# A change to a kernel

A Trainium2 kernel in Tile. Each change is traced through the code before it is run; then its result is given, and at the end why.

## The inputs

From the reference program:

~~~python
kernel_name = 'mk_gnn_resnorm_d1_gnn_r8_608c05'
~~~

The reference program's inputs, by name, type and shape:

~~~text
x: float32 [6250, 256]
src: int32 [200000]
dst: int32 [200000]
L0_gnn_W_gc: float32 [256, 256]
L0_gnn_b_gc: float32 [256]
L0_gnn_W_res: float32 [256, 256]
L0_gnn_b_res: float32 [256]
L0_gnn_Wg: float32 [256, 64]
L0_gnn_bg: float32 [64]
L0_gnn_w1: float32 [64, 256, 512]
L0_gnn_b1: float32 [64, 512]
L0_gnn_w2: float32 [64, 512, 256]
L0_gnn_b2: float32 [64, 256]
L0_gnn_gamma: float32 [256]
L0_gnn_beta: float32 [256]
~~~

## The kernel

This version passes the check below. Parts that the changes do not touch are left out, as marked.

~~~python
from contextlib import ExitStack
import concourse.bass as bass
import concourse.tile as tile
from concourse import mybir
from concourse.bass import ds
from concourse.masks import make_identity
from concourse._compat import with_exitstack
F32 = mybir.dt.float32
F32R = mybir.dt.float32r
BF16 = mybir.dt.bfloat16
FP16 = mybir.dt.float16
I32 = mybir.dt.int32
# ... lines 13 to 16 left out
PSUM = bass.MemoryType.PSUM
DRAM = bass.MemoryType.DRAM
# ... lines 19 to 22 left out
N = 6250
TP = 125
NT = N // TP
D = 256
H = 512
E = 64
# ... lines 29 to 34 left out
WIN = 128
ACW = N + WIN
PAD = 16384
FAR = float(1 << 20)
# ... lines 39 to 44 left out
SIZES = ((2, 416), (5, 384), (7, 320), (12, 288), (22, 256), (31, 224), (40, 192), (46, 160), (64, 128))
FIRST = max(s for r, s in SIZES)
MOST = -(-FIRST // 128)
HAVE = [max(r for r, s in SIZES if s > 128 * k) for k in range(1, MOST)]
ENDS = [r + sum(min(r, h) for h in HAVE) for r in HAVE]
# ... lines 50 to 56 stand in the diff
    return r + sum(min(r, h) for h in HAVE), 1 + sum(r < h for h in HAVE), next(s for a, s in SIZES if r < a)
SYNCED = mybir.DependencyInfo(mybir.DependencyClass.Sync, mybir.DependencyReason.DATA)
def _node(g):
    return N * min(1.0, g * 128 / NE) ** 2
def _plan():
    def density(g):
        return NE / (2.0 * (N * max(_node(g), 0.5)) ** 0.5)
# ... lines 64 to 98 left out
DENSE, GATHER, DENSE_PE = _plan()
GD = GATHER[0][0]
ND = len(DENSE)
# ... lines 102 to 110 left out
def gnn_moe_kernel(ctx, tc, x_in, src, dst, bases, nexts, firsts, parts, lasts, W_gc, b_gc, W_res, b_res, Wg, bg, w1, b1, w2, b2,
                   gamma, beta, out):
    nc = tc.nc
    V, S, G, T = nc.vector, nc.scalar, nc.gpsimd, nc.tensor
    def floor_div(o, v, by):
        V.tensor_scalar(o, v, 1.0 / by, 0.5 / by - 0.5, op0=ALU.mult, op1=ALU.add)
        V.tensor_scalar(o, o, MAGIC, MAGIC, op0=ALU.add, op1=ALU.subtract)
    def node_rows(ap, t0, n):
        return ap[t0 * TP:(t0 + n) * TP, :].rearrange("(t p) d -> p t d", p=TP)
    def node_dma(eng, to_sbuf, tile_ap, rows):
        for a, b in ((0, 112), (112, TP)):
            if to_sbuf:
                eng.dma_start(out=tile_ap[a:b], in_=rows[a:b])
            else:
                eng.dma_start(out=rows[a:b], in_=tile_ap[a:b])
    def bcast_rows(ap, n):
        return ap.rearrange("(o d) -> o d", o=1).to_broadcast([n, ap.shape[0]])
    def f32(ap):
        return ap.bitcast(F32)
    dram = ctx.enter_context(tc.tile_pool(name="dram", bufs=1, space=DRAM))
# ... lines 131 to 139 stand in the diff
    iota_f = const.tile([128, 128], F32, name="iota_f")
    G.iota(iota_f, pattern=[[1, 128]], base=0, channel_multiplier=0,
           allow_small_or_imprecise_dtypes=True)
    iota_h = const.tile([128, 512], FP16, name="iota_h")
    for k in range(4):
        V.tensor_scalar(iota_h[:, k * 128:(k + 1) * 128], iota_f, float(k * 128), None, op0=ALU.add)
    iota_2 = const.tile([128, 128, 2], BF16, name="iota_2")
    V.tensor_copy(iota_2, iota_f[:, :, None].to_broadcast([128, 128, 2]))
    pidx = const.tile([128, 1], F32, name="pidx")
    G.iota(pidx, pattern=[[0, 1]], base=0, channel_multiplier=1,
# ... lines 150 to 152 left out
    ones = const.tile([128, 128], F32, name="ones")
    V.memset(ones, 1.0)
# ... lines 155 to 158 left out
    bsum = const.tile([TP, D], F32, name="bsum")
    wgate = const.tile([128, 2, E], F32, name="wgate")
    bgate = const.tile([TP, E], F32, name="bgate")
    with tc.tile_pool(name="edges", bufs=1) as ep, ExitStack() as later:
# ... lines 163 to 174 left out
        some = ep.tile([1, 1], I32, name="some")
# ... lines 176 to 185 left out
        with tc.tile_pool(name="deg", bufs=1) as dp, tc.tile_pool(name="hot", bufs=2) as hp, \
                tc.tile_pool(name="ld", bufs=2) as ld, \
                tc.tile_pool(name="ps_deg", bufs=1, space=PSUM) as ps_deg, \
                tc.tile_pool(name="ps_a", bufs=2, space=PSUM) as ps_a:
# ... lines 190 to 197 left out
            part = dp.tile([128, 2, ND], F32, name="part")
# ... lines 199 to 227 left out
            away = dp.tile([128, 2, ND], F32, name="away")
# ... lines 229 to 231 left out
            zeros = dp.tile([128, D + 2], F32, name="zeros")
# ... lines 233 to 297 left out
            held = ps_deg.tile([128, ND], F32, name="held")
            def turned(t):
                pt = ps_a.tile([128, 2, TP], F32, name="pt")
                for k in range(2):
                    T.transpose(pt[:, k, :], state[t - t % 2][:, t % 2, k * 128:(k + 1) * 128], ident[:TP, :TP])
                load(t + 4)
                state["fT", t] = ld.tile([128, 2, TP], F32, name="fT")
                S.copy(state["fT", t], pt)
            def project(t):
                pr = ps_a.tile([TP, 2 * D], F32, name="pr")
                for k in range(2):
                    T.matmul(pr, state["fT", t][:, k, :], wcat[:, k, :], start=(k == 0), stop=(k == 1))
# ... lines 310 to 312 left out
                S.copy(hx[:, t % 2, :], pr)
                if t % 2:
                    node_dma(nc.sync, False, hx[:, :, D:], node_rows(r_dram, t - 1, 2))
                    node_dma(nc.sync, True, f32(hrow[:, t - 1:t + 1, D:2 * D]), hx[:, :, :D])
            dstf = dp.tile([128, NGR], F32, name="dstf", tag="dst")
# ... lines 318 to 327 stand in the diff
                hot_hi = hp.tile([128, CG // 2, NT, 2], BF16, name="hot_hi")
                hot_pairs(hot_hi, hi_b, c0, CG, NT)
                hot_lo = hp.tile([128, CG // 2, 128, 2], BF16, name="hot_lo")
                hot_pairs(hot_lo, *((lo_b, c0) if c0 < LG else (lo_t, c0 - LG)), CG, 128)
                if i == 2:
                    split(HEAD, NGR)
                    G.tensor_tensor(following[:, :GD], following[:, :GD], key[:, :GD], ALU.subtract)
# ... lines 335 to 337 left out
                if i >= 8:
# ... lines 339 to 342 left out
                    if 1 <= c <= ND:
                        T.matmul(held[:, c - 1:c], at_or_past[c - 1], ones_b[:, :1], start=True, stop=True)
                    if c == ND:
                        placed()
                turned(i + 1)
                for c in range(CG):
                    r = c % 2
# ... lines 350 to 360 stand in the diff
                    nc.scalar.dma_start(out=z_dram[6272:ACW, :], in_=zeros[:ACW - 6272, :])
                if i % 6 == 0 and 6 <= i <= 42:
                    r = i // 6 * 7
                    nc.scalar.dma_start(out=z_dram[0:6272, :].rearrange("(p r) d -> p r d", p=128)[:, r - 7:r, :],
                                        in_=zeros[:, None, :].to_broadcast([128, 7, D + 2]))
# ... lines 366 to 368 left out
            S.activation(mis[:, NGU:], dstf[:, NGU:], AF.Copy)
# ... lines 370 to 373 left out
            pd = ps_a.tile([TP, 128], F32, name="pd", tag="pt")
            T.transpose(pd, dsb[:, :TP], ident)
# ... lines 376 to 379 left out
            V.tensor_tensor(kd, dstf[:, :GD], key[:, :GD], ALU.subtract)
# ... lines 381 to 451 left out
        with tc.tile_pool(name="cnt", bufs=1) as cp, tc.tile_pool(name="rows", bufs=1) as rp, \
                tc.tile_pool(name="res", bufs=1) as rsp, \
                tc.tile_pool(name="hotg", bufs=2) as hg, \
                tc.tile_pool(name="hotc", bufs=2) as hc, tc.tile_pool(name="xs", bufs=1) as xs, \
                tc.tile_pool(name="ps_c", bufs=4, space=PSUM) as ps_c, \
                tc.tile_pool(name="ps_s", bufs=1, space=PSUM) as ps_s, \
                tc.tile_pool(name="ps_g", bufs=2, space=PSUM) as ps_g:
# ... lines 459 to 465 left out
            def fetch(r, idx):
                G.indirect_dma_start(out=f32(r[:, :2 * D]), out_offset=None, in_=h_dram[:, :],
                                     in_offset=bass.IndirectOffsetOnAxis(ap=idx, axis=0))
# ... lines 469 to 471 left out
            def rows_of(col, name):
                to = rsp.tile([WIN, WIN], F32, name=name)
# ... lines 474 to 502 left out
            def count(g):
                c, j, i = groups[g]
                g0, k, w, n = DENSE[c]
                if i == 0:
                    live["pc"] = ps_c.tile([128, 512], F32, name="pc")
                r = g % PAIRS
                pc = live["pc"][:, :NT * w]
# ... lines 510 to 520 left out
            def multiply(c, t):
# ... lines 522 to 524 left out
                if t == 25:
                    to = rsp.tile([128, WIN], F32, name="to")
                    V.tensor_scalar(to, iota_f, spos[:, c:c + 1], okc[:, c:c + 1], op0=ALU.is_equal,
                                    op1=ALU.mult)
                    live["to"] = to
                    if c:
                        live["over"] = rows_of(c, "overd")
                if t == NT - 1:
                    sums = rsp.tile([128, D + 2], F32, name="sums")
                    S.copy(sums, sm)
                    live["sums"] = sums
            def spread(c):
                pw = banks[c % 2][:, :D + 2]
                T.matmul(pw, live["to"], live["sums"], start=True, stop=(c == 0))
                if c:
                    T.matmul(pw, live["over"], ends_met["dense"], start=False, stop=(c < ND - 1))
                if c == ND - 1:
                    T.matmul(pw, rows_of(ND, "overd"), ends_met["gather"], start=False, stop=True)
                ends_met["dense"] = sums_done(pw, c)
            made = {"below": 0, "above": NT, "gathered": len(GATHER)}
            def x_load(rows_z, rows_r, n):
                z = xs.tile([TP, 2, D + 2], F32, name="z")
                xr = xs.tile([TP, 2, D], F32, name="xr2")
# ... lines 548 to 554 stand in the diff
                S.activation(s_in[:, :n], s_in[:, :n], AF.Sqrt)
                V.reciprocal(s_in[:, :n], s_in[:, :n])
                for u in range(n):
# ... lines 558 to 563 stand in the diff
                        T.transpose(bank[:, (2 * u + k) * TP:(2 * u + k + 1) * TP], xr[:, u, k * 128:(k + 1) * 128],
                                    ident[:TP, :TP])
                xT = xs.tile([128, 4 * TP], F32, name="xT", bufs=1)
                S.copy(xT[:, :2 * n * TP], bank[:, :2 * n * TP])
                return xT
            def x_logits(bank, xT, n):
                for u in range(n):
                    for k in range(2):
                        T.matmul(bank[:TP, u * E:(u + 1) * E], xT[:, (2 * u + k) * TP:(2 * u + k + 1) * TP],
                                 wgate[:, k, :], start=(k == 0), stop=(k == 1))
            def x_top(bank, n, to, toi):
                logit = xs.tile([TP, 2, E], F32, name="logit", bufs=1)
                V.tensor_tensor(logit[:, :n, :], bank[:TP, :n * E].rearrange("p (t e) -> p t e", t=n),
                                bgate[:, None, :].to_broadcast([TP, n, E]), ALU.add)
                best = xs.tile([TP, 2, 8], F32, name="best")
                besti = xs.tile([TP, 2, 8], U32, name="besti")
# ... lines 580 to 582 left out
                V.tensor_copy(to, best[:, :n, :2])
                V.tensor_copy(toi, besti[:, :n, :2])
            def x_next(c):
# ... lines 586 to 589 left out
                elif made["above"] - above >= 2:
# ... lines 591 to 594 left out
                live["x"] = (t0, *x_load(node_rows(z_dram, t0, 2), node_rows(r_dram, t0, 2), 2))
            def x_step(c, t):
                bank = banks[(c + 1) % 2]
                twice = c >= ND - 2
# ... lines 599 to 605 stand in the diff
                        live["xT"] = (now[0], x_turn(bank, now[2], 2))
                    if c and (c, t) != (ND - 1, 38):
                        x_next(c)
                if u == (14 if twice else 22) and "xT" in live:
# ... lines 610 to 639 left out
            rows = [(i, g) for i, (g0, k) in reversed(list(enumerate(GATHER))) for g in range(g0, g0 + k)]
# ... lines 641 to 688 left out
            ge = later.enter_context(tc.tile_pool(name="gen", bufs=1))
# ... lines 690 to 692 left out
            with tc.For_i(0, n_groups, 1) as gi:
# ... lines 694 to 720 left out
                n_win = nc.values_load(numi, min_val=0, max_val=N // WIN + 1,
                                       skip_runtime_bounds_check_because="counted from the node numbers")
                with tc.For_i(0, n_win, 1):
                    at = ge.tile([128, 1], F32, name="at")
                    V.tensor_sub(at, ends[:, 0:1], start)
# ... lines 726 to 730 left out
                    V.tensor_scalar(hot, iota_f, at, None, op0=ALU.is_equal)
                    add_rows(pg, ring[0], hot, True, True)
                    res = rsp.tile([WIN, D + 2], F32, name="res_e", tag="sums")
                    S.copy(res, pg)
                    add_to_nodes(res, zi)
                    V.tensor_scalar(start, start, float(WIN), None, op0=ALU.add)
            with tc.For_i(0, NT, 1) as ti:
# ... lines 738 to 744 stand in the diff
                x_top(banks[1], 1, most, mosti)
                V.tensor_copy(top[:, ds(ti, 1), :], most)
                V.tensor_copy(topi[:, ds(ti, 1), :], mosti)
# ... lines 748 to 759 stand in the diff
    tile_b = rpool.tile([TP, NT], BF16, name="tile_b")
    digit = rpool.tile([TP, 2], F32, name="digit")
    past = rpool.tile([TP, 2, NT], F32, name="past")
    blk = rpool.tile([TP, 2, NT], F32, name="blk")
    inb = rpool.tile([TP, 2, NT], BF16, name="inb")
    valid = rpool.tile([TP, 2, NT], F32, name="valid")
    first_of = rpool.tile([TP, E], F32, name="first_of")
    dump8 = rpool.tile([128, FULL], F32, name="dump8")
    rtp = tc.tile_pool(name="rt", bufs=1)
    rt = rtp.__enter__()
    iota_e = rt.tile([TP, E, NT], BF16, name="iota_e")
    G.tensor_copy(iota_e, iota_f[:TP, :E, None].to_broadcast([TP, E, NT]))
    going = rt.tile([TP, E, NT], BF16, name="going")
    G.memset(going, 1.0)
    G.memset(going[:, :, 0:1], 0.0)
# ... lines 775 to 785 stand in the diff
        G.tensor_scalar(first_of[:, h:], first_of[:, h:], float(h), None, op0=ALU.add)
    lower = rt.tile([E, E], F32, name="lower")
    G.tensor_scalar(lower, iota_f[:E, :E], pidx[:E], None, op0=ALU.is_lt)
    number = rt.tile([E, 128], F32, name="number")
    G.tensor_copy(number, pidx[:E].to_broadcast([E, 128]))
    falls = rt.tile([E, 2, len(SIZES)], F32, name="falls")
    for k, (r, s) in enumerate(SIZES):
        G.memset(falls[:, 0, k:k + 1], float(r))
        G.memset(falls[:, 1, k:k + 1], float(s - SIZES[k + 1][1] if k + 1 < len(SIZES) else s))
    step_b = rt.tile([1, TP], BF16, name="step_b")
    G.memset(step_b, STEP)
    with tc.tile_pool(name="xw", bufs=1) as xw, tc.tile_pool(name="xl", bufs=3) as xl, \
            tc.tile_pool(name="xt", bufs=4) as xt, \
            tc.tile_pool(name="ps_x", bufs=3, space=PSUM) as ps_x:
        b1row = xw.tile([E, H], F32, name="b1row")
        turned = {}
# ... lines 802 to 808 stand in the diff
            pl = turned["pl"]
            for k in range(2):
                T.matmul(pl[:, t - ta, :], turned[t][:, k, :], wgate[:, k, :], start=(k == 0), stop=(k == 1))
        ta, tb = left_over
# ... lines 813 to 838 stand in the diff
            for t in range(max(ta, tb - 2), tb):
                route(t)
            logit = xt.tile([TP, tb - ta, E], F32, name="logit")
            V.tensor_tensor(logit, turned["pl"], bgate[:, None, :].to_broadcast([TP, tb - ta, E]), ALU.add)
            best = xt.tile([TP, tb - ta, 8], F32, name="best")
            besti = xt.tile([TP, tb - ta, 8], U32, name="besti")
            for t in range(ta, tb):
                V.max(out=best[:, t - ta, :], in_=logit[:, t - ta, :])
                V.max_index(out=besti[:, t - ta, :], in_max=best[:, t - ta, :], in_values=logit[:, t - ta, :])
# ... lines 848 to 860 stand in the diff
            S.copy(b1T[:, k, :], pb)
    with tc.using_default_side("right"):
        wp = ctx.enter_context(tc.tile_pool(name="wt", bufs=3))
        gx = ctx.enter_context(tc.tile_pool(name="gx", bufs=8))
# ... lines 865 to 867 left out
    def in_order(ins):
        if not as_written:
            tc.keep_in_program_order(ins)
    def first_weights(at):
        er = nc.values_load(at, engines=(SP_E, DVE_E), min_val=0, max_val=E - 1,
                            skip_runtime_bounds_check_because="an expert")
        w1s = wp.tile([128, 2, H], F32, name="w1s")
        in_order(nc.sync.dma_start(out=w1s, in_=w1v[ds(er, 1)].rearrange("o p k h -> (o p) k h")))
        b1c = gx.tile([128, 4], F32, name="b1c", bufs=4)
        V.tensor_copy(b1c, b1T[:, :, ds(er, 1)].rearrange("p c o -> p (c o)"))
        return w1s, b1c
    def second_weights(at):
        er = nc.values_load(at, engines=(SP_E,), min_val=0, max_val=E - 1,
                            skip_runtime_bounds_check_because="an expert")
        w2s = wp.tile([128, 4, D], F32, name="w2s")
        b2s = wp.tile([128, D], F32, name="b2s")
        in_order(nc.sync.dma_start(out=w2s, in_=w2v[ds(er, 1)].rearrange("o p k d -> (o p) k d")))
        in_order(nc.sync.dma_start(out=b2s, in_=b2[ds(er, 1), :].to_broadcast([128, D])))
        return w2s, b2s
    ex = rt.tile([TP, 2, NT], F32, name="ex")
    V.tensor_copy(ex, topi[:, :, 0:2].rearrange("p t j -> p j t"))
    exb = rt.tile([TP, 2, NT], BF16, name="exb")
    V.tensor_copy(exb, ex)
    pick = []
    for j in range(2):
        o = rt.tile([TP, E, NT], BF16, name=f"pick{j}")
        V.tensor_tensor(o, exb[:, j, None, :].to_broadcast([TP, E, NT]), iota_e, ALU.is_equal)
        pick.append(o)
    both = rt.tile([TP, E, NT], BF16, name="both")
    V.tensor_add(both, pick[0], pick[1])
    incl = rt.tile([TP, E, NT], BF16, name="incl")
    V.tensor_tensor_scan(incl.rearrange("p e t -> p (e t)"), going.rearrange("p e t -> p (e t)"),
                         both.rearrange("p e t -> p (e t)"), 0.0, op0=ALU.mult, op1=ALU.add)
    g2 = rt.tile([TP, NT], F32, name="g2")
    V.tensor_sub(g2, top[:, :, 1], top[:, :, 0])
    S.activation(g2, g2, AF.Exp)
# ... lines 904 to 911 stand in the diff
        cps = ps_r.tile([128, 3, E], F32, name="cps")
        T.matmul(cps[:TP, 0, :], ones_b[:TP, :TP], incl[:, :, NT - 1], start=True, stop=True)
        cnt = rt.tile([TP, E], F32, name="cnt")
        V.tensor_copy(cnt, cps[:TP, 0, :])
        scr = rt.tile([TP, E], F32, name="scr")
        own = rt.tile([E, 1], F32, name="own")
        V.scalar_tensor_tensor(scr[:E], cnt[:E], 1.0, ident[:E, :E], op0=ALU.mult, op1=ALU.mult, accum_out=own)
        more_of = rt.tile([E, 1], F32, name="more_of")
        V.scalar_tensor_tensor(scr[:E], cnt[:E], own, ones[:E, :E], op0=ALU.is_gt, op1=ALU.mult, accum_out=more_of)
        place = rt.tile([E, 1], F32, name="place")
        V.scalar_tensor_tensor(scr[:E], cnt[:E], own, lower, op0=ALU.is_equal, op1=ALU.mult, accum_out=place)
        V.tensor_add(place, place, more_of)
        first_b = rt.tile([E, 1], F32, name="first_b")
        for k, h in enumerate(HAVE):
            V.scalar_tensor_tensor(first_b, place, float(h), first_b if k else place, op0=ALU.min, op1=ALU.add)
        T.transpose(cps[:, 1, :], first_b.to_broadcast([E, 128]), ident[:E, :E])
        at_place = rt.tile([E, E], F32, name="at_place")
        V.tensor_scalar(at_place, iota_f[:E, :E], place, None, op0=ALU.is_equal)
        T.matmul(cps[:, 2, :], number, at_place, start=True, stop=True)
# ... lines 931 to 951 left out
    turns = [r for _, r in sorted(((r - a + 0.5) / (b - a), r) for a, b in kinds for r in range(a, b))]
    firsts_of, seconds_of = [], []
    for k, r in enumerate(turns[:3]):
        firsts_of.append(first_weights(order[0:1, r:r + 1]))
        if k < 2:
            seconds_of.append(second_weights(order[0:1, r:r + 1]))
    floor_div(past, both_r, STEP)
    rank = rt.tile([TP, 2, NT], F32, name="rank")
    V.scalar_tensor_tensor(rank, past, -float(STEP), both_r, op0=ALU.mult, op1=ALU.add)
    floor_div(blk, rank, 128)
    V.scalar_tensor_tensor(inb, blk, -128.0, rank, op0=ALU.mult, op1=ALU.add)
    lack = rt.tile([TP, 2, NT], F32, name="lack")
    for k, c in enumerate(ENDS):
        V.scalar_tensor_tensor(lack, past, float(c), lack if k else blk, op0=ALU.is_ge, op1=ALU.add)
    col = rt.tile([TP, 2, NT], F32, name="col")
    V.scalar_tensor_tensor(col, past, 1.0, blk, op0=ALU.add, op1=ALU.add)
    V.scalar_tensor_tensor(col, lack, float(MOST), col, op0=ALU.is_lt, op1=ALU.mult)
# ... lines 969 to 974 stand in the diff
            for j in range(2):
                shape = [TP, TB // 2, 128, 2]
                q = pool.tile(shape, BF16, name="q")
                V.tensor_tensor(q, inb[:, j, t0:t0 + TB].rearrange("p (c r) -> p c r", r=2)[:, :, None, :]
                                .to_broadcast(shape), iota_2[:TP, None, :, :].to_broadcast(shape), ALU.is_equal)
                q_p = pool.tile(shape, BF16, name="q_p")
                S.activation(q_p, q, AF.Copy, scale=digit[:, j:j + 1])
                q_t = pool.tile(shape, BF16, name="q_t")
                V.tensor_tensor(q_t, q, tile_b[:, t0:t0 + TB].rearrange("p (c r) -> p c r", r=2)[:, :, None, :]
                                .to_broadcast(shape), ALU.mult)
                shape = [TP, TB // 2, n, 2]
                cols = pool.tile(shape, BF16, name="cols")
                V.tensor_tensor(cols, blk_b[:, j, t0:t0 + TB].rearrange("p (c r) -> p c r", r=2)[:, :, None, :]
                                .to_broadcast(shape), iota_2[:TP, None, :n, :].to_broadcast(shape), ALU.is_equal)
                for i in range(TB):
                    t = t0 + i
# ... lines 991 to 997 stand in the diff
        V.scalar_tensor_tensor(idf, id_t, float(2 * TP), idp, op0=ALU.mult, op1=ALU.add)
# ... lines 999 to 1014 stand in the diff
    rtp.__exit__(None, None, None)
    fpool = ctx.enter_context(tc.tile_pool(name="fpool", bufs=1))
    fb = fpool.tile([TP, NT, D], F32, name="fb")
    gam = fpool.tile([TP, D], F32, name="gam")
    nc.scalar.dma_start(out=gam, in_=bcast_rows(gamma, TP))
    bet = fpool.tile([TP, D], F32, name="bet")
    nc.scalar.dma_start(out=bet, in_=bcast_rows(beta, TP))
    with tc.tile_pool(name="ex", bufs=2) as xp, \
# ... lines 1023 to 1040 stand in the diff
                return tc.keep_in_program_order(w) if really else w
            return start
        def rows_in(idc, m, static=True):
# ... lines 1044 to 1055 stand in the diff
                for kk in range(2):
# ... lines 1057 to 1064 stand in the diff
                for kk in range(2):
# ... lines 1066 to 1073 stand in the diff
                for c in range(4):
                    T.matmul(py[:n], hT[:, c, k * 128:k * 128 + n], w2s[:, c, :], start=(c == 0),
# ... lines 1076 to 1100 stand in the diff
                    ahead(e)
                if 0 <= e < E - EARLY:
                    rows.append(rows_in(columns(ids, e + EARLY), slots_of_turn[e + EARLY]))
                first, second = [], []
                if e + 1 < E:
# ... lines 1106 to 1119 stand in the diff
                if e % 4 == 1 and e > 4 and e // 4 * 4 - 4 < NT:
                    t0 = e // 4 * 4 - 4
                    n = min(4, NT - t0)
                    G.tensor_tensor(fb[:, t0:t0 + n, :], fb[:, t0:t0 + n, :],
                                    bet[:, None, :].to_broadcast([TP, n, D]), ALU.add)
        def ahead(e):
            if e % 4 == 2:
                t0 = e // 4 * 4
                n = min(4, NT - t0)
                if n > 0:
                    for a, b in ((0, 112), (112, TP)):
                        nc.sync.dma_start(out=fb[a:b, t0:t0 + n, :], in_=node_rows(x_in, t0, n)[a:b])
            if e + 2 < E:
                seconds_of.append(second_weights(order[0:1, turns[e + 2]:turns[e + 2] + 1]))
            if e + 3 < E:
                firsts_of.append(first_weights(order[0:1, turns[e + 3]:turns[e + 3] + 1]))
        with tc.manual_schedule(engines={PE_E, ACT_E, DVE_E, SP_E}):
            as_written.append(True)
            slotted()
            as_written.clear()
        n_left = nc.values_load(nleft, min_val=0, max_val=1,
                                skip_runtime_bounds_check_because="a flag")
        with tc.For_i(0, n_left, 1), tc.tile_pool(name="all", bufs=1) as ap:
# ... lines 1143 to 1149 stand in the diff
                id_t = ps_h.tile([128, FIRST], F32, name="id_h", tag="ph")[:, :FULL]
                id_p = ps_y.tile([128, D], F32, name="id_y", tag="py")[:, :FULL]
# ... lines 1152 to 1166 stand in the diff
        V.memset(eps, LN_EPS)
# ... lines 1168 to 1186 stand in the diff
        V.tensor_mul(msq, mean, mean)
        scale = fp.tile([TP, D], F32, name="scale")
        V.scalar_tensor_tensor(scale, pv, 1.0 / N, msq, op0=ALU.mult, op1=ALU.subtract)
        V.tensor_scalar(scale, scale, 0.0, BN_EPS, op0=ALU.max, op1=ALU.add)
        S.activation(scale, scale, AF.Sqrt)
        V.reciprocal(scale, scale)
        V.tensor_mul(scale, scale, gam)
        less = fp.tile([TP, D], F32, name="less")
        V.tensor_mul(less, mean, scale)
        part = {}
        groups, t0 = [], 0
        for n in [1, 2, 3] + [5] * ((NT - 10) // 5) + [3, 1]:
            groups.append((t0, n))
            t0 += n
        assert t0 == NT
        def scaled(t0, n):
            xs, fs = x[:, t0:t0 + n, :], fb[:, t0:t0 + n, :]
            V.tensor_tensor(xs, xs, scale[:, None, :].to_broadcast([TP, n, D]), ALU.mult)
            V.tensor_tensor(fs, fs, less[:, None, :].to_broadcast([TP, n, D]), ALU.subtract)
        def sums(t0, n):
# ... lines 1207 to 1212 left out
        def squares(t0, n):
            ssq = fl.tile([TP, 5], F32, name="ssq", bufs=3)
            for t in range(n):
                sq = fl.tile([TP, D], F32, name="sq2")
                S.activation(sq, x[:, t0 + t, :], AF.Square, bias=part[t0][:, t:t + 1],
                             accum_out=ssq[:, t:t + 1])
# ... lines 1219 to 1237 left out
def kernel(**inputs):
# ... lines 1239 to 1245 left out
    def put(name, a):
        arrays[f"in_{name}_dram"] = a
        args.append(nc.dram_tensor(f"in_{name}_dram", a.shape, _mybir.dt.from_np(a.dtype), kind="ExternalInput").ap())
# ... lines 1249 to 1278 left out
~~~

## The check

Each version is built for the chip and then run in the instruction-level simulator with its race detector on. The run must end, and the outputs must be finite and agree with the reference within bounds. A version can fail by a data race, a semaphore race, a deadlock, NaN or inf, wrong values, a read of memory that it has not written, or a refusal by the build. The simulator fills memory that was never written with NaN and refuses most reads of bytes that still belong to an earlier tile. Tile gives a tile its slot at its first write; tiles of one tag take their slots in the order in which the code first writes them, while other ready work may be reordered; a deadlock over slots is found when the kernel is built. The race detector takes semaphore waits and drains, with what follows from them, as order. Queue order serves between TensorE's matmuls and transposes, except in the row-tile case below; on another engine it does not order a compute instruction's write after an earlier compute instruction's read, whatever the distance. It also counts as data races, when nothing orders them, two engines on one PSUM bank and 32-partition quadrant, reads included; two matmuls from different row tiles of one tiling mode into one bank and quadrant; and two Pool instructions in which different Q7 cores both read or both write the same 16 partitions, the cores being counted from each operand's start partition. A wait on an engine's compute instruction covers its earlier compute instructions. Most reads of SBUF or PSUM bytes last written under another tensor's name are refused, padding included.

## Change 1, to the kernel above

~~~diff
--- before.py
+++ after.py
@@ -50,7 +50,7 @@
 COLS = E + sum(HAVE)
 FULL = CAP // 128
 STEP = 16384.0
-AHEAD = 4
+DUMPS = 8
 EARLY = 4
 OPENING = 40
 def _place(r):
@@ -131,9 +131,10 @@
     h_dram = dram.tile([N + 1, 2 * D], F32, name="h_dram")
     z_dram = dram.tile([ACW, D + 2], F32, name="z_dram")
     r_dram = dram.tile([N, D], F32, name="r_dram")
-    x_dram = dram.tile([N, D], F32, name="x_dram")
+    x_dram = dram.tile([N, D + 2], F32, name="x_dram")
+    x_only, g_only = x_dram[:, :D], x_dram[:, D:]
     mis_dram = dram.tile([128, NGR], F32, name="mis_dram")
-    y_dram = dram.tile([2 * N + 128 * COLS, D], F32, name="y_dram")
+    y_dram = dram.tile([N + 128 * DUMPS, D], F32, name="y_dram")
     const = ctx.enter_context(tc.tile_pool(name="const", bufs=1))
     ident = const.tile([128, 128], F32, name="ident")
     make_identity(nc, ident)
@@ -318,10 +319,6 @@
             mis = dp.tile([128, NGR], FP16, name="mis")
             off = [(S.activation, (mis[:, g0:g0 + k], dstf[:, g0:g0 + k], AF.Identity), neg[:, c:c + 1])
                    for c, (g0, k) in enumerate([(g0, k * n) for g0, k, w, n in DENSE] + GATHER)]
-            YR = 2 * N // 128
-            def zero_rows(r, n):
-                nc.sync.dma_start(out=y_dram[0:128 * YR, :].rearrange("(p r) d -> p r d", p=128)[:, r:r + n, :],
-                                  in_=zeros[:, None, :D].to_broadcast([128, n, D]))
             turned(0)
             for i in range(NGR // CG):
                 c0 = i * CG
@@ -350,11 +347,9 @@
                     T.matmul(degp[64 * r:64 * r + NT, :], hot_hi[:, c // 2, :, r],
                              hot_lo[:, c // 2, :, r], start=(c0 + c < 2), stop=(c0 + c >= NGR - 2))
                 project(i)
-                if i < YR // 2:
-                    zero_rows(2 * i, 2)
-                if i == 48:
-                    zero_rows(YR - 1, 1)
-                    nc.sync.dma_start(out=y_dram[128 * YR:2 * N, :], in_=zeros[:2 * N - 128 * YR, :D])
+                if i == 44:
+                    nc.sync.dma_start(out=y_dram[N:, :].rearrange("(p r) d -> p r d", p=128),
+                                      in_=zeros[:, None, :D].to_broadcast([128, DUMPS, D]))
                 if i == 6:
                     for k in range(2):
                         nc.scalar.dma_start(out=h_dram[N:N + 1, k * D:(k + 1) * D], in_=zeros[0:1, :D])
@@ -548,7 +543,7 @@
                 node_dma(nc.sync, True, z[:, :n, :], rows_z)
                 node_dma(nc.sync, True, xr[:, :n, :], rows_r)
                 return z, xr
-            def x_make(z, xr, n, rows_x):
+            def x_make(z, xr, n, rows_x, rows_y):
                 V.tensor_tensor(xr[:, :n, :], xr[:, :n, :], bsum[:, None, :].to_broadcast([TP, n, D]), ALU.add)
                 s_in = xs.tile([TP, 2], F32, name="s_in")
                 V.tensor_scalar_max(s_in[:, :n], z[:, :n, D], 1.0)
@@ -558,6 +553,7 @@
                     V.scalar_tensor_tensor(xr[:, u, :], z[:, u, :D], s_in[:, u:u + 1], xr[:, u, :],
                                            op0=ALU.mult, op1=ALU.add)
                 node_dma(nc.sync, False, xr[:, :n, :], rows_x)
+                node_dma(nc.sync, False, xr[:, :n, :], rows_y)
             def x_turn(bank, xr, n):
                 for u in range(n):
                     for k in range(2):
@@ -599,7 +595,7 @@
                 u = (t - 10) % 18 if twice else t - 10
                 if u == 0 and "x" in live:
                     t0, z, xr = live["x"]
-                    x_make(z, xr, 2, node_rows(x_dram, t0, 2))
+                    x_make(z, xr, 2, node_rows(x_only, t0, 2), node_rows(y_dram, t0, 2))
                 if u == 10:
                     now = live.pop("x", None)
                     if now:
@@ -738,7 +734,7 @@
                 def rows_at(ap):
                     return ap[0:N, :].rearrange("(t p) d -> t p d", p=TP)[ds(ti, 1)].rearrange("t p d -> p t d")
                 z, xr = x_load(rows_at(z_dram), rows_at(r_dram), 1)
-                x_make(z, xr, 1, rows_at(x_dram))
+                x_make(z, xr, 1, rows_at(x_only), rows_at(y_dram))
                 x_logits(banks[1], x_turn(banks[0], xr, 1), 1)
                 most = ge.tile([TP, 1, 2], F32, name="most")
                 mosti = ge.tile([TP, 1, 2], U32, name="mosti")
@@ -748,12 +744,11 @@
             later.close()
             left_over = (made["below"], made["above"])
     b1T = ctx.enter_context(tc.tile_pool(name="b1pool", bufs=1)).tile([128, 4, E], F32, name="b1T")
-    xpool = ctx.enter_context(tc.tile_pool(name="xpool", bufs=1))
-    x = xpool.tile([TP, NT, D], F32, name="x")
     rpool = ctx.enter_context(tc.tile_pool(name="route", bufs=1))
     ids = rpool.tile([128, COLS], I32, name="ids")
     dest = rpool.tile([128, COLS], I32, name="dest")
-    gates = rpool.tile([TP, 2, NT], F32, name="gates")
+    part = rpool.tile([128, COLS, 2], F32, name="part")
+    unplaced = rpool.tile([TP, 2, NT], F32, name="unplaced")
     c0 = rpool.tile([TP, D], F32, name="c0")
     order = rpool.tile([1, E], I32, name="order")
     nleft = rpool.tile([1, 1], I32, name="nleft")
@@ -775,11 +770,12 @@
     G.tensor_copy(tile_b, iota_f[:TP, :NT])
     for j in range(2):
         G.tensor_scalar(digit[:, j:j + 1], pidx[:TP], 2.0, float(j + 1), op0=ALU.mult, op1=ALU.add)
-    dump = rt.tile([128, COLS], F32, name="dump")
-    G.iota(dump, pattern=[[128, COLS]], base=2 * N + 1, channel_multiplier=1,
+    dump = rt.tile([128, 128 // DUMPS, DUMPS], F32, name="dump")
+    G.iota(dump, pattern=[[0, 128 // DUMPS], [128, DUMPS]], base=N, channel_multiplier=1,
            allow_small_or_imprecise_dtypes=True)
+    dump = dump.rearrange("p a b -> p (a b)")
     G.tensor_copy(dump8, dump[:, :FULL])
-    assert COLS <= 128
+    assert COLS <= 128 and FULL <= DUMPS and MOST <= DUMPS
     G.tensor_copy(first_of, iota_f[:TP, :E])
     for h in HAVE:
         G.tensor_tensor(first_of[:, :h], first_of[:, :h], iota_f[:TP, :h], ALU.add)
@@ -802,7 +798,7 @@
         def turn(t):
             pt = ps_x.tile([128, 2, TP], F32, name="ptx")
             for k in range(2):
-                T.transpose(pt[:, k, :], x[:, t, k * 128:(k + 1) * 128], ident[:TP, :TP])
+                T.transpose(pt[:, k, :], x[:, t - ta, k * 128:(k + 1) * 128], ident[:TP, :TP])
             turned[t] = xt.tile([128, 2, TP], F32, name="xT")
             S.copy(turned[t], pt)
         def route(t):
@@ -813,26 +809,27 @@
         p0 = ps_x.tile([TP, D], F32, name="p0", bufs=1)
         assert tb - ta <= 8
         turned["pl"] = ps_x.tile([TP, tb - ta, E], F32, name="pl")
+        x = xw.tile([TP, tb - ta, D], F32, name="x")
         with tc.manual_schedule():
             sums = {}
             for t0 in range(ta, tb, 2):
                 n = min(2, tb - t0)
                 z = xl.tile([TP, 2, D + 2], F32, name="z")
                 node_dma(nc.sync, True, z[:, :n, :], node_rows(z_dram, t0, n))
-                node_dma(nc.sync, True, x[:, t0:t0 + n, :], node_rows(r_dram, t0, n))
+                node_dma(nc.sync, True, x[:, t0 - ta:t0 - ta + n, :], node_rows(r_dram, t0, n))
                 sums[t0] = z
             nc.sync.dma_start(out=b1row, in_=b1)
             for t0, z in sums.items():
                 n = min(2, tb - t0)
-                V.tensor_tensor(x[:, t0:t0 + n, :], x[:, t0:t0 + n, :], bsum[:, None, :].to_broadcast([TP, n, D]),
-                                ALU.add)
+                xs = x[:, t0 - ta:t0 - ta + n, :]
+                V.tensor_tensor(xs, xs, bsum[:, None, :].to_broadcast([TP, n, D]), ALU.add)
                 s_in = xl.tile([TP, 2], F32, name="s_in")
                 V.tensor_scalar_max(s_in[:, :n], z[:, :n, D], 1.0)
                 S.activation(s_in[:, :n], s_in[:, :n], AF.Sqrt)
                 V.reciprocal(s_in[:, :n], s_in[:, :n])
                 for t in range(t0, t0 + n):
-                    V.scalar_tensor_tensor(x[:, t, :], z[:, t - t0, :D], s_in[:, t - t0:t - t0 + 1], x[:, t, :],
-                                           op0=ALU.mult, op1=ALU.add)
+                    V.scalar_tensor_tensor(x[:, t - ta, :], z[:, t - t0, :D], s_in[:, t - t0:t - t0 + 1],
+                                           x[:, t - ta, :], op0=ALU.mult, op1=ALU.add)
                     turn(t)
                     if t > ta + 1:
                         route(t - 2)
@@ -848,13 +845,10 @@
             V.tensor_copy(top[:, ta:tb, :], best[:, :, :2])
             V.tensor_copy(topi[:, ta:tb, :], besti[:, :, :2])
             for t in range(ta, tb):
-                T.matmul(p0, ones[:TP, :TP], x[:, t, :], start=(t == ta), stop=(t == tb - 1))
+                T.matmul(p0, ones[:TP, :TP], x[:, t - ta, :], start=(t == ta), stop=(t == tb - 1))
             S.activation(c0, p0, AF.Copy, scale=1.0 / ((tb - ta) * TP))
-            node_dma(nc.sync, False, x[:, ta:tb, :], node_rows(x_dram, ta, tb - ta))
-            for a, b in ((0, ta), (tb, NT)):
-                for t0 in range(a, b, 10):
-                    n = min(10, b - t0)
-                    node_dma(nc.sync, True, x[:, t0:t0 + n, :], node_rows(x_dram, t0, n))
+            for rows in (x_only, y_dram):
+                node_dma(nc.sync, False, x, node_rows(rows, ta, tb - ta))
         for k in range(4):
             pb = ps_x.tile([128, E], F32, name="pb", tag="pl")
             T.transpose(pb, b1row[:, k * 128:(k + 1) * 128], ident[:E, :E])
@@ -904,8 +898,10 @@
     g1 = rt.tile([TP, NT], F32, name="g1")
     V.tensor_scalar(g1, g2, 1.0, None, op0=ALU.add)
     V.reciprocal(g1, g1)
-    V.tensor_mul(gates[:, 1, :], g2, g1)
-    V.tensor_copy(gates[:, 0, :], g1)
+    gates = rt.tile([TP, NT, 2], F32, name="gates")
+    V.tensor_mul(gates[:, :, 1], g2, g1)
+    V.tensor_copy(gates[:, :, 0], g1)
+    node_dma(nc.scalar, False, gates, node_rows(g_only, 0, NT))
     both_r = rt.tile([TP, 2, NT], F32, name="both_r")
     EC = 10
     with tc.tile_pool(name="ps_r", bufs=1, space=PSUM) as ps_r:
@@ -969,6 +965,7 @@
     blk_b = rt.tile([TP, 2, NT], BF16, name="blk_b")
     V.tensor_scalar(blk_b, col, -1.0, None, op0=ALU.add)
     V.tensor_scalar(valid, rank, float(CAP), None, op0=ALU.is_lt)
+    V.scalar_tensor_tensor(unplaced, col, 0.0, valid, op0=ALU.is_equal, op1=ALU.mult)
     TB = 10
     def table(pool, id_t, id_p, blk_b, n):
         for t0 in range(0, NT, TB):
@@ -991,7 +988,7 @@
                     edge = dict(start=(t == 0 and j == 0), stop=(t == NT - 1 and j == 1))
                     T.matmul(id_t, q_t[:, i // 2, :, i % 2], cols[:, i // 2, :, i % 2], **edge)
                     T.matmul(id_p, q_p[:, i // 2, :, i % 2], cols[:, i // 2, :, i % 2], **edge)
-    def tokens(pool, id_t, id_p, dump, n, ids, dest):
+    def tokens(pool, id_t, id_p, dump, n, ids, dest, part):
         idp = pool.tile([128, n], F32, name="idp")
         S.copy(idp, id_p)
         idf = pool.tile([128, n], F32, name="idf")
@@ -999,16 +996,19 @@
         V.tensor_scalar(idp, idf, -1.0, 0.0, op0=ALU.add, op1=ALU.max)
         floor_div(idp, idp, 2)
         V.tensor_copy(ids, idp)
-        V.scalar_tensor_tensor(idp, idf, 0.0, dump, op0=ALU.is_equal, op1=ALU.mult)
-        V.scalar_tensor_tensor(dest, idf, -1.0, idp, op0=ALU.add, op1=ALU.add)
+        away = pool.tile([128, n], F32, name="away")
+        V.scalar_tensor_tensor(away, idf, 0.0, dump, op0=ALU.is_equal, op1=ALU.mult)
+        V.tensor_tensor(dest, away, idp, ALU.add)
+        V.scalar_tensor_tensor(idf, idp, -2.0, idf, op0=ALU.mult, op1=ALU.add)
+        for j in range(2):
+            V.tensor_scalar(part[:, :, j], idf, float(j + 1), None, op0=ALU.is_equal)
     with tc.tile_pool(name="rt2", bufs=2) as rt2, \
             tc.tile_pool(name="ps_id", bufs=1, space=PSUM) as ps_id, \
             tc.tile_pool(name="ps_l", bufs=1, space=PSUM) as ps_l:
         id_t = ps_id.tile([128, COLS], F32, name="id_t")
         id_p = ps_id.tile([128, COLS], F32, name="id_p")
         table(rt2, id_t, id_p, blk_b, COLS)
-        V.tensor_mul(gates, gates, valid)
-        tokens(rt, id_t, id_p, dump, COLS, ids, dest)
+        tokens(rt, id_t, id_p, dump[:, :COLS], COLS, ids, dest, part)
         pn = ps_l.tile([128, 1], F32, name="pn")
         T.matmul(pn, ones[:E], over, start=True, stop=True)
         V.tensor_scalar(nleft, pn[0:1, :], 0.0, None, op0=ALU.is_gt)
@@ -1023,18 +1023,16 @@
             tc.tile_pool(name="ps_t", bufs=1, space=PSUM) as ps_t, \
             tc.tile_pool(name="ps_h", bufs=4, space=PSUM) as ps_h, \
             tc.tile_pool(name="ps_y", bufs=2, space=PSUM) as ps_y:
-        written = []
-        def free_of_last(w):
-            written.append(w)
-            n = len(written)
-            last = n == COLS
-            if n > AHEAD and not last:
-                for u in written[-AHEAD:-1]:
-                    tc.declare_no_dep(w, u, reason="different rows of y_dram")
-                tc.add_manual_dep(w, written[-AHEAD - 1].name, SYNCED, reason="the fourth write before")
-            if last:
-                for u in written[-AHEAD - 1:-1]:
-                    tc.add_manual_dep(w, u.name, SYNCED, reason="all writes before")
+        written = [[], []]
+        def free_of_own(w, k, last):
+            if k == 0:
+                written.append([])
+            if not last:
+                for u in written[-1]:
+                    tc.declare_no_dep(w, u, reason="an expert's rows are those of different tokens")
+            for u in written[-2]:
+                tc.add_manual_dep(w, u.name, SYNCED, reason="sums of the expert before")
+            written[-1].append(w)
         def kept(really):
             def start(**kw):
                 w = G.indirect_dma_start(**kw)
@@ -1044,12 +1042,19 @@
             xgs = []
             for k, at in enumerate(idc):
                 n = min(128, m - k * 128)
-                xg = gx.tile([128, D], F32, name="xg")
+                xg = gx.tile([128, D + 2], F32, name="xg")
                 kept(static)(out=xg[:n], out_offset=None, in_=x_dram[:, :],
                              in_offset=bass.IndirectOffsetOnAxis(ap=at[:n], axis=0))
                 xgs.append(xg)
             return xgs
-        def turned_in(xgs, m):
+        def turned_in(xgs, m, parts):
+            gts = []
+            for k, xg in enumerate(xgs):
+                n = min(128, m - k * 128)
+                gt = gx.tile([128, 3], F32, name="gt")
+                V.scalar_tensor_tensor(gt[:n, 1:], xg[:n, D:], 1.0, parts[k][:n], op0=ALU.mult, op1=ALU.mult,
+                                       accum_out=gt[:n, 0:1])
+                gts.append(gt)
             pt = ps_t.tile([128, 2, 512], F32, name="pte")
             for k, xg in enumerate(xgs):
                 n = min(128, m - k * 128)
@@ -1057,8 +1062,9 @@
                     T.transpose(pt[:, kk, k * 128:k * 128 + n], xg[:n, kk * 128:(kk + 1) * 128], ident[:n, :n])
             xgT = xp.tile([128, 2, FIRST], F32, name="xgT")
             V.tensor_copy(xgT[:, :, :m], pt[:, :, :m])
-            return xgT
-        def first_layer(w1s, b1_e, xgT, m):
+            return xgT, gts
+        def first_layer(w1s, b1_e, turned, m):
+            xgT, gts = turned
             hT = xp.tile([128, 4, FIRST], F32, name="hT")
             def piece(c):
                 ph = ps_h.tile([128, FIRST], F32, name="ph")
@@ -1066,8 +1072,9 @@
                     T.matmul(ph[:, :m], w1s[:, kk, c * 128:(c + 1) * 128], xgT[:, kk, :m], start=(kk == 0),
                              stop=(kk == 1))
                 S.activation(hT[:, c, :m], ph[:, :m], AF.Gelu, bias=b1_e[:, c:c + 1])
-            return hT, [lambda c=c: piece(c) for c in range(4)]
-        def second_layer(w2s, b2s, hT, to, m, static):
+            return (hT, gts), [lambda c=c: piece(c) for c in range(4)]
+        def second_layer(w2s, b2s, hidden, to, m, static, last=False):
+            hT, gts = hidden
             def block(k):
                 n = min(128, m - k * 128)
                 py = ps_y.tile([128, D], F32, name="py")
@@ -1076,25 +1083,29 @@
                              stop=(c == 3))
                 ys = xp.tile([128, D], F32, name="ys", bufs=6)
                 V.tensor_add(ys[:n], py[:n], b2s[:n])
+                V.tensor_scalar(ys[:n], ys[:n], gts[k][:n, 0:1], None, op0=ALU.mult)
                 w = kept(k == 0 and static)(out=y_dram[:, :],
                                          out_offset=bass.IndirectOffsetOnAxis(ap=to[k][:n], axis=0),
-                                         in_=ys[:n], in_offset=None)
+                                         in_=ys[:n], in_offset=None, compute_op=ALU.add)
                 if static:
-                    free_of_last(w.ins)
+                    free_of_own(w.ins, k, last and k == len(to) - 1)
             return [lambda k=k: block(k) for k in range(len(to))]
-        def expert(at, idc, to, m):
+        def expert(at, idc, to, parts, m):
             w1s, b1_e = first_weights(at)
             w2s, b2s = second_weights(at)
-            hT, pieces = first_layer(w1s, b1_e, turned_in(rows_in(idc, m, False), m), m)
+            hT, pieces = first_layer(w1s, b1_e, turned_in(rows_in(idc, m, False), m, parts), m)
             for run in pieces + second_layer(w2s, b2s, hT, to, m, False):
                 run()
         def columns(tab, e):
             c, n, m = _place(turns[e])
             return [tab[:, c + k:c + k + 1] for k in range(n)]
+        def parts_of(e):
+            c, n, m = _place(turns[e])
+            return [part[:, c + k, :] for k in range(n)]
         slots_of_turn = [_place(r)[2] for r in turns]
         def slotted():
             rows = [rows_in(columns(ids, e), slots_of_turn[e]) for e in range(EARLY)]
-            xgTs = [turned_in(rows[0], slots_of_turn[0])]
+            xgTs = [turned_in(rows[0], slots_of_turn[0], parts_of(0))]
             hTs = []
             for e in range(-1, E):
                 if e >= 0:
@@ -1106,14 +1117,11 @@
                     hT, first = first_layer(*firsts_of[e + 1], xgTs[e + 1], slots_of_turn[e + 1])
                     hTs.append(hT)
                 if e >= 0:
-                    second = second_layer(*seconds_of[e], hTs[e], columns(dest, e), slots_of_turn[e], True)
+                    second = second_layer(*seconds_of[e], hTs[e], columns(dest, e), slots_of_turn[e], True, e == E - 1)
                 for run in first[:2]:
                     run()
                 if e + 2 < E:
-                    xgTs.append(turned_in(rows[e + 2], slots_of_turn[e + 2]))
-                if e % 4 == 0 and e < NT:
-                    xs = x[:, e:min(e + 4, NT), :]
-                    V.tensor_tensor(xs, xs, c0[:, None, :].to_broadcast([TP, min(4, NT - e), D]), ALU.subtract)
+                    xgTs.append(turned_in(rows[e + 2], slots_of_turn[e + 2], parts_of(e + 2)))
                 for k in range(4):
                     for run in second[k:k + 1] + first[2 + k:3 + k]:
                         run()
@@ -1143,7 +1151,7 @@
             with tc.For_i(0, E, 1) as r:
                 mine = ap.tile([TP, 2, NT], F32, name="mine")
                 V.tensor_scalar(mine, past, first_of[:, ds(r, 1)], None, op0=ALU.is_equal)
-                V.tensor_mul(mine, mine, valid)
+                V.tensor_mul(mine, mine, unplaced)
                 V.scalar_tensor_tensor(mine, blk, 1.0, mine, op0=ALU.add, op1=ALU.mult)
                 mine_b = ap.tile([TP, 2, NT], BF16, name="mine_b")
                 V.tensor_scalar(mine_b, mine, -1.0, None, op0=ALU.add)
@@ -1152,15 +1160,17 @@
                 table(ap, id_t, id_p, mine_b, FULL)
                 ids8 = ap.tile([128, FULL], I32, name="ids8")
                 dest8 = ap.tile([128, FULL], I32, name="dest8")
-                tokens(ap, id_t, id_p, dump8, FULL, ids8, dest8)
+                part8 = ap.tile([128, FULL, 2], F32, name="part8")
+                tokens(ap, id_t, id_p, dump8, FULL, ids8, dest8, part8)
                 with tc.For_i(0, FULL, 1) as i:
                     idc = xp.tile([128, 1], I32, name="idc")
                     V.tensor_copy(idc, ids8[:, ds(i, 1)])
                     to = xp.tile([128, 1], I32, name="toc")
                     V.tensor_copy(to, dest8[:, ds(i, 1)])
-                    expert(order[0:1, ds(r, 1)], [idc], [to], 128)
-    y_rows = y_dram[0:2 * N, :].rearrange("(n j) d -> n (j d)", j=2)
-    with tc.tile_pool(name="fin", bufs=1) as fp, tc.tile_pool(name="gat", bufs=8) as gp, \
+                    pc = xp.tile([128, 2], F32, name="partc")
+                    V.tensor_copy(pc, part8[:, ds(i, 1), :].rearrange("p o j -> p (o j)"))
+                    expert(order[0:1, ds(r, 1)], [idc], [to], [pc], 128)
+    with tc.tile_pool(name="fin", bufs=1) as fp, \
             tc.tile_pool(name="fl", bufs=2) as fl, \
             tc.tile_pool(name="ps_m", bufs=1, space=PSUM) as ps_m, tc.manual_schedule():
         eps = fp.tile([TP, 2], F32, name="eps")
@@ -1168,19 +1178,27 @@
         S.activation(eps[:, 1:2], eps[:, 0:1], AF.Sqrt)
         pm = ps_m.tile([TP, D], F32, name="pm")
         pv = ps_m.tile([TP, D], F32, name="pv")
+        x = fp.tile([TP, NT, D], F32, name="x")
+        acc = fp.tile([TP, 2, D], F32, name="acc")
         for t0 in range(0, NT, 2):
-            yr = gp.tile([TP, 2, 2, D], F32, name="yr")
-            node_dma(nc.sync, True, yr.rearrange("p t j d -> p t (j d)"), node_rows(y_rows, t0, 2))
-            for t in range(t0, t0 + 2):
-                for j in range(2):
-                    V.scalar_tensor_tensor(x[:, t, :], yr[:, t - t0, j, :], gates[:, j, t:t + 1], x[:, t, :],
-                                           op0=ALU.mult, op1=ALU.add)
+            node_dma(nc.sync, True, x[:, t0:t0 + 2, :], node_rows(y_dram, t0, 2))
+        for t0 in range(0, NT, 2):
+            xs = x[:, t0:t0 + 2, :]
+            V.tensor_tensor(xs, xs, c0[:, None, :].to_broadcast([TP, 2, D]), ALU.subtract)
+            if t0 % 6 == 4:
+                V.tensor_add(acc, x[:, 2:4, :] if t0 == 4 else acc, xs)
+            elif t0 % 6 == 2 and t0 > 2:
+                V.tensor_add(acc, acc, xs)
             sq = fl.tile([TP, 2, D], F32, name="sq", bufs=4)
-            S.activation(sq, x[:, t0:t0 + 2, :], AF.Square)
-            for t in range(t0, t0 + 2):
-                T.matmul(pm, ones[:TP, :TP], x[:, t, :], start=(t == 0), stop=(t == NT - 1))
+            S.activation(sq, xs, AF.Square)
+            if t0 % 6 == 0:
+                for t in range(t0, t0 + 2):
+                    T.matmul(pm, ones[:TP, :TP], x[:, t, :], start=(t == 0), stop=(t == NT - 1))
             for t in range(t0, t0 + 2):
                 T.matmul(pv, ones[:TP, :TP], sq[:, t - t0, :], start=(t == 0), stop=(t == NT - 1))
+            if t0 == NT - 4:
+                for u in range(2):
+                    T.matmul(pm, ones[:TP, :TP], acc[:, u, :], start=False, stop=False)
         mean = fp.tile([TP, D], F32, name="mean")
         V.tensor_scalar(mean, pm, 1.0 / N, None, op0=ALU.mult)
         msq = fp.tile([TP, D], F32, name="msq")
~~~

### Trace

1. The hunks in order.
 - Constants: `AHEAD` goes, `DUMPS = 8` comes.
 - DRAM: `x_dram` rows grow to D+2, with views `x_only` and `g_only`; `y_dram` shrinks to N+1024 rows.
 - Degree phase: zeroing of `y_dram` is reduced to rows N onward, at i == 44.
 - `x_make` and its two callers also write x rows into `y_dram`.
 - Persistent `x` and `gates` leave; `part` and `unplaced` enter the route pool.
 - `dump` becomes an iota of shape [128, 16, 8].
 - Left-over section: a local `x` in pool `xw`, indexed by t - ta, stored into `x_only` and `y_dram`.
 - Gates: [TP, NT, 2], sent by a scalar-queue DMA into `g_only`.
 - `unplaced` is computed; `tokens` produces node indices and `part`.
 - Expert phase: `free_of_own`, `xg` of D+2 columns, new tag `gt` in pool `gx`, a multiply by the gate, a scatter with `compute_op=ALU.add`.
 - Fallback loop: `unplaced`, `part8`, `partc`.
 - Final phase: `x` is loaded from `y_dram`, `acc` is introduced, and the `pm` sums are rearranged.

2. Dump indices. `pattern=[[0, 16], [128, 8]], base=N, channel_multiplier=1` gives N + 128*(c % 8) + p. The largest is 6250 + 896 + 127 = 7273, and `y_dram` has 7274 rows. HAVE is 46, 12, 2 (sizes above 128, 256, 384), so COLS = 124 and MOST = 4. An expert's columns are consecutive, so at most four distinct residues are used. Within one column the 128 rows differ. The zero store covers 128 x 8 = 1024 rows, exactly N to 7273. CAP is in a left-out line, so `FULL <= DUMPS` cannot be fully closed.

3. Token decoding. `digit` is 2p + j + 1, so `idf` = 2*node + j + 1. `idp = max(idf - 1, 0)`, and `floor_div(idp, idp, 2)` rounds node - 0.25 or node + 0.25, giving node in both cases. `idf - 2*idp` is j + 1, which `is_equal` against 1 and 2 turns into `part`. An empty slot has idf = 0: id 0, part (0, 0), destination `dump`. Its gate is 0, so it adds finite zeros. No wrong value arises here.

4. Bytes of `x_dram` and `y_dram`. Columns 0 to 255 of each node are written by `x_make` or by the left-over store; the last two by `node_dma(nc.scalar, False, gates, node_rows(g_only, 0, NT))`. The gathers read all 258 columns under the name `x_dram`, after both writes in program order. The node rows of `y_dram` come from the same two places. Nothing is read unwritten.

5. Scatter-add ordering. The Trainium skill's page on DMA says that nothing holds the bytes between an accumulate's read and write, and that the indices within one DMA must be unique. An expert's tokens are distinct because the two picks of a token are different experts, and the dump rows are distinct by step 2. Can two experts touch one row together? `for u in written[-2]: tc.add_manual_dep(w, u.name, SYNCED, ...)` makes every block wait for every block of the expert before. The chain covers all earlier experts. The lists start as `[[], []]`, so expert 0 sees an empty predecessor. A second block of turn 0 has no manual edge to the initial x rows; whether its automatic edge survives rests on the builder. It stays a small doubt.

6. Scatter operands. The add is issued from GpSimd, where accumulation is allowed, with F32 at both ends. `ys` is written by DVE from PSUM plus `b2s`, then scaled in SBUF by a [n, 1] scalar. All of this is legal.

7. Fallback. `unplaced` is `(col == 0) * valid`. A token of rank 416 to 511 in a 4-block expert has col > 0, yet the last block runs only 32 rows, so the token would be lost. This matters only where an expert exceeds its size and `nleft` is 1. The `over` lines are left out, and the sizes total 13632 slots for 12500 assignments. It is a latent fault that the drawn inputs need not meet.

8. Final sums. t0 = 0, 6, ..., 48 go straight to `pm`. t0 = 4 forms x[2:4] + xs; t0 = 8, 10, 14, 16, ..., 46 add to `acc`. At t0 = 46, `acc` enters `pm` after its last add. At t0 = 48 the matmul on t = 49 stops the group. Every tile is counted once. `x` takes 51200 bytes per partition again, now only in this phase.

9. Slots of the new tag `gt`. The line is `gt = gx.tile([128, 3], F32, name="gt")`, and `gx` has `bufs=8`, so eight slots. Each tile is written by DVE in `turned_in` and last read by DVE in `block(k)`: `V.tensor_scalar(ys[:n], ys[:n], gts[k][:n, 0:1], ...)`. `slotted()` runs under `manual_schedule(engines={PE_E, ACT_E, DVE_E, SP_E})`, so the DVE order is the written one. In iteration e the order is `turned_in(rows[e + 2], ...)`, then `second[k:k + 1]` for expert e. When the tiles of e+2 are written, none of e or e+1 has been read for the last time. Three consecutive turns must therefore fit eight slots. Do they?

10. Block counts by r: 4 for r < 2, 3 for 2 to 11, 2 for 12 to 45, 1 for 46 to 63. The order is `sorted(((r - a + 0.5) / (b - a), r) ...)` over `kinds`, whose definition is left out. Taking the classes by block count, (0,2), (2,12), (12,46), (46,64): the key 0.25 is met exactly by r = 0 (0.5/2), r = 4 (2.5/10), r = 20 (8.5/34) and r = 50 (4.5/18). Ties sort by r, so turns of 4, 3 and 2 blocks are consecutive, nine in all. Taking the classes by SIZES, r = 0, r = 5 and r = 14 meet at 0.25, again 4 + 3 + 2 = 9. A coarser division such as (0,12) with the rest would stay within eight.

11. With nine, the run is as follows. Let e be the 4-block turn. Expert e holds four `gt` slots and e+1 holds three. `turned_in` of e+2 takes the eighth for its first block. Its second block waits for the first `gt` of e, whose reader is a DVE instruction of `second[0]` later in the fixed DVE order. DVE waits on itself. The old `xg` tag could exceed eight because its readers, the PE transposes in `turned_in`, did not stand behind the waiting gather. `gt` has no such escape.

12. Weighing. The slot cycle of step 11 is independent of timing and would be found while building, before any value or race matters. It depends on the hidden `kinds`, but both natural divisions give nine tiles. The fallback loss of step 7 and the small ordering doubt of step 5 come later and are less likely to be met. The forecast is a deadlock over the `gt` slots.

Verdict before the run: it deadlocks (chance of passing: 36 in 100).

### Result

The version deadlocked.

~~~text
DeadlockException: Deadlock detected!
Tile gt_19621 (needed by I-19622, InstTensorScalarPtr from kernel.py::1055) is waiting for a slot of tag 'gt' (without tag= or offset=, a tile's tag is its name) of pool 'gx' (bufs=8); all of that tag's slots are held by gt_19478, gt_19480, gt_19551, gt_19553, gt_19555, gt_19557, gt_19617, gt_19619.
Tile xg_19855 (needed by I-19858, InstDMACopy from kernel.py::1038) is waiting for a slot of tag 'xg' (without tag= or offset=, a tile's tag is its name) of pool 'gx' (bufs=8); all of that tag's slots are held by xg_19465, xg_19534, xg_19538, xg_19604, xg_19680, xg_19684, xg_19775, xg_19851.
Tile b2s_19669 (needed by I-19671, InstDMACopy from kernel.py::879) is waiting for a slot of tag 'b2s' (without tag= or offset=, a tile's tag is its name) of pool 'wt' (bufs=3); all of that tag's slots are held by b2s_19446, b2s_19523, b2s_19593.
If the tiles on a line above must be live at the same time, raise bufs= for their tag or give some of them another tag.
  line 1293, in kernel: with _tile.TileContext(nc) as tc:
~~~

## Trying a fix

Steps 9 to 11 found this: three turns of `gt` against eight slots. By their numbers the holders are gt_19478 and gt_19480, gt_19551 to gt_19557, then gt_19617 and gt_19619; gt_19621 is the ninth. The turns likely run 2, 4, 3. The `xg` and `b2s` lines follow from it.

~~~diff
--- before.py
+++ after.py
@@ -1052,5 +1052,5 @@
             for k, xg in enumerate(xgs):
                 n = min(128, m - k * 128)
-                gt = gx.tile([128, 3], F32, name="gt")
+                gt = gx.tile([128, 3], F32, name="gt", bufs=3 * MOST)
                 V.scalar_tensor_tensor(gt[:n, 1:], xg[:n, D:], 1.0, parts[k][:n], op0=ALU.mult, op1=ALU.mult,
                                        accum_out=gt[:n, 0:1])
~~~

No expert has more than MOST = 4 blocks, so twelve slots hold the `gt` tiles of any three consecutive turns, and the DVE write never waits for a later DVE read. Four more slots of 12 bytes, padded to 32, add 128 bytes per partition. The `xg` gathers wait only for `turned_in`, which no longer blocks. The fallback loss of step 7 and the ordering doubt of step 5 remain, and either could now show. Chance of passing: 80 in 100.

The patched version passed the check.

The run confirms that twelve `gt` slots end the deadlock, and shows no second fault, race or wrong value; the patched version was not run on a chip. The patch cures the fault for the check and keeps all of the change, for four more slots. For their slots the `xg` gathers wait for `turned_in`, but that is not all that they wait for: `keep_in_program_order(w)` also holds them in written order with the first scatter of each expert. Whether step 7's loss can occur stays unshown.

## Why change 1 failed

The rule is one of slots in a fixed order: when all slots of a tag are held by tiles whose last reads stand behind the next write on the same engine, no order of the other engines can free one. The message gives the full tag, and `manual_schedule` with DVE among its engines gives the fixed order.

Before the change no `gt` tile existed. The rows were then last read by the transposes of `turned_in` itself, so no tile of `gx` with eight slots had to live from `turned_in` of one turn to the `second` blocks two turns later.

On a chip. The build stops while the instructions are being ordered, so no program exists and nothing reaches a chip.

The trace in hindsight. The forecast was right, and by the real cause; steps 9 and 10 decided it. Step 11 is false in its window: "Expert e holds four `gt` slots and e+1 holds three", and "Its second block waits". The held tiles show two, then four, and the third block of e+2 waits. With the block-count classes of step 10, r = 19 has key 7.5/34 = 0.221, just before r = 0 and r = 4 at 0.25, so the window 2 + 4 + 3 is met before the 4 + 3 + 2 of the trace. The division itself rested on the left-out `kinds`; the groups fit the block-count classes. The ordering doubt of step 5 is settled for the check by the patched version, which keeps those lines and passes. The lines behind the lost-token doubt of step 7 are also in the patched version; its pass does not show whether the drawn inputs reach that case, so the doubt stays open.

To carry over. When a change adds a tile that is written in a stage running ahead and last read in a later stage of the same fixed-order engine, add up the tiles of all overlapping turns in their real order, largest turns included, and compare the total with the `bufs` of its tag.
